# A change to a kernel

A Trainium2 kernel in raw Bass. Each change is traced through the code before it is run; then its result is given, and at the end why.

## The kernel

This version passes the check below.

~~~python
from contextlib import ExitStack
import concourse.bass as bass
from concourse import mybir
F32 = mybir.dt.float32
F32R = mybir.dt.float32r
I32 = mybir.dt.int32
ALU = mybir.AluOpType
ACT = mybir.ActivationFunctionType
AX_X = mybir.AxisListType.X
P = 128
BANK = 512
NEG_INF = -1e30
def cond_resid_kernel(nc, x, fside, shared_gate, prompt_type, Wg, Wu, Wd, Sg, Su, Sd, W1, b1, v, out):
    B, S, D = x.shape
    E, _, F = Wg.shape
    A = W1.shape[1]
    KD = D // P
    NT = S // BANK
    NJ = S // P
    NEXP = E + 1
    TILES = 4
    STEPS = NEXP * F // (P * TILES)
    HALVES = F // (P * TILES)
    UNITS = TILES * NT
    UB = STEPS * UNITS
    SLOT = 2
    NSLOT = TILES // SLOT
    SW = SLOT * P
    LAG = 2
    HS = LAG
    LAST = UNITS + UNITS // 2
    JB = BANK // D
    NB = NJ // JB
    BUSY_BEFORE_X, BUSY_BEFORE_W = 9, 16
    PIECE = 2
    XA = D + 4
    x_dram = x.rearrange("b (h j p) d -> b h p j d", p=P, j=PIECE)
    out_dram = out.rearrange("b (h j p) d -> b h p j d", p=P, j=PIECE)
    with ExitStack() as ctx:
        def sb(name, shape, dt=F32):
            return ctx.enter_context(nc.sbuf_tensor(name, shape, dt))
        def bank(name):
            return ctx.enter_context(nc.psum_tensor(name, [P, BANK], F32))
        def sem(name):
            return ctx.enter_context(nc.semaphore(name))
        x_nat = sb("x_nat", [P, B, NJ, D])
        xT = sb("xT", [P, B, KD, S])
        xT_hi = sb("xT_hi", [P, B, KD, S], F32R)
        xT_lo = sb("xT_lo", [P, B, KD, S], F32R)
        raw_gu = sb("raw_gu", [P, NSLOT, 2 * KD, SW])
        raw_d = sb("raw_d", [P, NSLOT, SLOT, D])
        wgu_hi = sb("wgu_hi", [P, TILES, 2 * KD, P], F32R)
        wgu_lo = sb("wgu_lo", [P, TILES, 2 * KD, P], F32R)
        wd_hi = sb("wd_hi", [P, TILES, D], F32R)
        wd_lo = sb("wd_lo", [P, TILES, D], F32R)
        gate_silu = sb("gate_silu", [P, 2, BANK])
        h = sb("h", [P, 2, BANK])
        h_hi = sb("h_hi", [P, HS, BANK], F32R)
        h_lo = sb("h_lo", [P, HS, BANK], F32R)
        probs = sb("probs", [P, B, E])
        sg = sb("sg", [P, B])
        sg_rest = sb("sg_rest", [P, B])
        gates = sb("gates", [P, B, NEXP, HALVES])
        ptype_i = sb("ptype_i", [P, B], I32)
        ptype = sb("ptype", [P, B])
        is_pre = sb("is_pre", [P, B])
        is_post = sb("is_post", [P, B])
        w_before = sb("w_before", [P, B])
        w_after = sb("w_after", [P, B])
        w_self = sb("w_self", [P, B])
        f_before = sb("f_before", [P, B])
        f_after = sb("f_after", [P, B])
        f_self = sb("f_self", [P, B])
        W1_sb = sb("W1_sb", [P, KD, A])
        b1_sb = sb("b1_sb", [A, 1])
        v_sb = sb("v_sb", [A, 1])
        v_rep = sb("v_rep", [A, P])
        ones = sb("ones", [P, P])
        zero = sb("zero", [P, 1])
        warm = sb("warm", [P, 1])
        ident = sb("ident", [P, P])
        before = sb("before", [P, P])
        after = sb("after", [P, P])
        eye = sb("eye", [P, NJ, NJ])
        pos_i = sb("pos_i", [P, NJ], I32)
        pos = sb("pos", [P, NJ])
        mask = sb("mask", [P, B, P])
        blk_mask = sb("blk_mask", [NJ, B, S])
        cnt_rest = sb("cnt_rest", [P, B])
        cnt_slope = sb("cnt_slope", [P, B])
        cnt = sb("cnt", [P, B, NJ])
        attnT = sb("attnT", [A, B, S])
        score = sb("score", [P, B, S])
        score_self = sb("score_self", [P, B, S])
        max_before = sb("max_before", [P, B, S])
        qmax = sb("qmax", [P, B, S])
        score_col = sb("score_col", [P, B, NJ])
        blk_max = sb("blk_max", [P, B, NJ])
        blk_max_diag = sb("blk_max_diag", [NJ, B, NJ])
        blk_max_col = sb("blk_max_col", [NJ, B])
        e_blk = sb("e_blk", [P, B, NJ])
        e_diag = sb("e_diag", [P, B, NJ, NJ])
        carry = sb("carry", [NJ, B, S])
        blk_before, blk_after = (qmax[0:NJ, i, :].rearrange("i (j p) -> i j p", p=P) for i in range(2))
        probT = score_self[:].rearrange("p b (j q) -> p b j q", q=P)
        x1 = sb("x1", [P, B, NJ, XA])
        blk_sum = sb("blk_sum", [NJ, B, D + 1])
        den = sb("den", [P, B, NJ])
        rden = sb("rden", [P, B, NJ])
        acc = [[bank(f"acc{d}{t}") for t in range(NT)] for d in range(KD)]
        gate_ps = bank("gate_ps")
        up_ps = bank("up_ps")
        spare = [bank(f"spare{i}") for i in range(2)]
        x_loaded = [[sem(f"x_loaded{b}{i}") for i in range(NJ // PIECE)] for b in range(B)]
        gates_loaded = sem("gates_loaded")
        l1_loaded = sem("l1_loaded")
        ones_ready = sem("ones_ready")
        warm_done = sem("warm_done")
        ident_ready = sem("ident_ready")
        const_step = sem("const_step")
        gate_step = sem("gate_step")
        xT_done = sem("xT_done")
        xT_copied = sem("xT_copied")
        x_hi_done = sem("x_hi_done")
        x_split0 = sem("x_split0")
        x_hi1_done = sem("x_hi1_done")
        x_split1 = sem("x_split1")
        staged = [sem(f"staged{s}") for s in range(NSLOT)]
        g0_hi_done = sem("g0_hi_done")
        g0_split = sem("g0_split")
        gu_hi_done = sem("gu_hi_done")
        gu_split = sem("gu_split")
        d_hi_done = sem("d_hi_done")
        d_split = sem("d_split")
        gate_done = sem("gate_done")
        up_done = sem("up_done")
        silu_done = sem("silu_done")
        h_done = sem("h_done")
        h_hi_done = sem("h_hi_done")
        h_split = sem("h_split")
        down_done = sem("down_done")
        x1T_done = sem("x1T_done")
        attn_done = sem("attn_done")
        tanh_done = sem("tanh_done")
        x1_done = sem("x1_done")
        x1_copied = sem("x1_copied")
        score_done = sem("score_done")
        score_copied = sem("score_copied")
        self_copied = sem("self_copied")
        col_done = sem("col_done")
        col_ready = sem("col_ready")
        dve_l1 = sem("dve_l1")
        e_done = sem("e_done")
        carry_arg = sem("carry_arg")
        carry_done = sem("carry_done")
        prob_done = sem("prob_done")
        sum_done = sem("sum_done")
        sum_copied = sem("sum_copied")
        pool_done = sem("pool_done")
        out_done = sem("out_done")
        stored = sem("stored")
        MAXIMA = ("before0", "after0", "before", "after", "max1", "qmax", "parg")
        BLOCKS = ("blkmax", "diag", "blkcol", "earg")
        DVE_L1 = {}
        def dve_steps(b, *names):
            for name in names:
                DVE_L1[name, b] = len(DVE_L1) + 1
        HEAD = 2
        dve_steps(0, "before0", "after0", "colprod", *MAXIMA[2:], *BLOCKS, "ediag")
        dve_steps(0, *(f"{x}{j}" for j in range(HEAD) for x in ("den", "rden")))
        dve_steps(1, *BLOCKS, *MAXIMA[:4], "ediag", *MAXIMA[4:])
        dve_steps(0, *(f"{x}{j}" for j in range(HEAD, NJ) for x in ("den", "rden")))
        dve_steps(1, *(f"{x}{j}" for j in range(NJ) for x in ("den", "rden")))
        CONST_STEPS = 2 + 4 + 1 + 2 + 1 + 1 + 6 + 3 + 3 + B * (2 + 4 + 3 + 2)
        ATTN = spare
        X1 = [spare[1], spare[0]]
        SCORE = [spare, [acc[d][NT - 1] for d in range(KD)]]
        COL = spare[0][:, 0:NJ]
        SUM = [ps[0:NJ, 0:D + 1] for ps in (gate_ps, acc[0][NT - 1])]
        POOLED = [up_ps, gate_ps, *(acc[d][0] for d in range(KD))]
        block = ctx.enter_context(nc.Block())
        @block.sync
        def _(sp):
            def load_x(b, t):
                n = NJ // PIECE // NT
                for i in range(t * n, (t + 1) * n):
                    sp.dma_start(x_nat[:, b, i * PIECE:(i + 1) * PIECE, :], x_dram[b, i]).then_inc(x_loaded[b][i], 16)
            def load_slot(s, g, u, d, f0):
                for n, w in enumerate((g, u)):
                    sp.dma_start(raw_gu[:, s, n * KD:(n + 1) * KD, :],
                                 w[:, f0:f0 + SW].rearrange("(k p) f -> p k f", p=P)).then_inc(staged[s], 16)
                sp.dma_start(raw_d[:, s, :, :],
                             d[f0:f0 + SW, :].rearrange("(j p) d -> p j d", p=P)).then_inc(staged[s], 16)
            def load_expert(g, u, d, slot0, fresh=False):
                for n in range(HALVES * NSLOT):
                    if not (fresh and n < NSLOT):
                        sp.wait_ge(d_split, (slot0 + n - NSLOT + 1) * SLOT)
                    load_slot(n % NSLOT, g, u, d, n * SW)
            per = HALVES * NSLOT
            load_x(0, 0)
            load_slot(0, Wg[0], Wu[0], Wd[0], 0)
            load_x(0, 1)
            load_slot(1, Wg[0], Wu[0], Wd[0], SW)
            for t in range(NT):
                load_x(1, t)
            sp.dma_start(ptype_i[:], prompt_type.unsqueeze(0).broadcast_to([P, B])).then_inc(l1_loaded, 16)
            sp.dma_start(W1_sb[:], W1.rearrange("(k p) a -> p k a", p=P)).then_inc(l1_loaded, 16)
            sp.dma_start(b1_sb[:], b1.unsqueeze(1)).then_inc(l1_loaded, 16)
            sp.dma_start(v_sb[:], v.unsqueeze(1)).then_inc(l1_loaded, 16)
            for n in range(NSLOT, per):
                sp.wait_ge(d_split, (n - NSLOT + 1) * SLOT)
                load_slot(n % NSLOT, Wg[0], Wu[0], Wd[0], n * SW)
            with sp.Fori(1, E) as e:
                load_expert(Wg[e], Wu[e], Wd[e], e * per)
            load_expert(Sg, Su, Sd, E * per)
            with sp.Fori(0, E) as e:
                load_expert(Wg[e], Wu[e], Wd[e], e * per + NEXP * per)
            load_expert(Sg, Su, Sd, (NEXP + E) * per)
            for b in range(B):
                for i in range(NJ // PIECE):
                    sp.wait_ge(out_done, b * NJ + (i + 1) * PIECE)
                    sp.dma_start(out_dram[b, i], x_nat[:, b, i * PIECE:(i + 1) * PIECE, :]).then_inc(stored, 16)
            sp.wait_ge(stored, 16 * B * NJ // PIECE)
        @block.gpsimd
        def _(pool):
            steps = [0]
            def const(ins):
                steps[0] += 1
                ins.then_inc(const_step, 1)
                pool.wait_ge(const_step, steps[0])
            nc.gpsimd.memset(zero[:], 0.0).then_inc(ones_ready, 1)
            nc.gpsimd.memset(ones[:], 1.0).then_inc(ones_ready, 1)
            pool.wait_ge(ones_ready, 2)
            nc.gpsimd.affine_select(out=ident[:], in_=ones[:], compare_op=ALU.is_equal, fill=0.0, base=0,
                                    pattern=[[1, P]], channel_multiplier=-1).then_inc(ident_ready, 1)
            def split_tile(f, step, first=False):
                s, j = f // SLOT, f % SLOT
                n = step * TILES + f
                if j == 0:
                    pool.wait_ge(staged[s], (step + 1) * 3 * 16)
                gu = raw_gu[:, s, :, j * P:(j + 1) * P]
                if not first:
                    pool.wait_ge(up_done, (n - TILES + 1) * NT)
                parts = (slice(0, KD), slice(KD, 2 * KD)) if first and f == 0 else (slice(0, 2 * KD),)
                for i, w in enumerate(parts):
                    hi_done, split = (g0_hi_done, g0_split) if i + 1 < len(parts) else (gu_hi_done, gu_split)
                    nc.gpsimd.tensor_tensor(wgu_hi[:, f, w, :], gu[:, w, :],
                                            zero[:, 0:1].unsqueeze(2).broadcast_to([P, w.stop - w.start, P]),
                                            ALU.add).then_inc(hi_done, 1)
                    pool.wait_ge(hi_done, n + 1)
                    nc.gpsimd.tensor_tensor(wgu_lo[:, f, w, :], gu[:, w, :], wgu_hi[:, f, w, :].bitcast(F32),
                                            ALU.subtract).then_inc(split, 1)
                if not first:
                    pool.wait_ge(down_done, (n - TILES + 1) * NT)
                nc.gpsimd.tensor_tensor(wd_hi[:, f, :], raw_d[:, s, j, :], zero[:, 0:1].broadcast_to([P, D]),
                                        ALU.add).then_inc(d_hi_done, 1)
                pool.wait_ge(d_hi_done, n + 1)
                nc.gpsimd.tensor_tensor(wd_lo[:, f, :], raw_d[:, s, j, :], wd_hi[:, f, :].bitcast(F32),
                                        ALU.subtract).then_inc(d_split, 1)
            for f in range(TILES):
                split_tile(f, 0, first=True)
            pool.wait_ge(xT_copied, 2 * KD * NT)
            for k in range(KD):
                for t in range(NT):
                    half = slice(t * BANK, (t + 1) * BANK)
                    nc.gpsimd.tensor_copy(xT_hi[:, 1, k, half], xT[:, 1, k, half]).then_inc(x_hi1_done, 1)
                    pool.wait_ge(x_hi1_done, k * NT + t + 1)
                    nc.gpsimd.tensor_tensor(xT_lo[:, 1, k, half], xT[:, 1, k, half],
                                            xT_hi[:, 1, k, half].bitcast(F32), ALU.subtract).then_inc(x_split1, 1)
            def split_steps(first, end):
                with pool.Fori(first, end) as step:
                    for f in range(TILES):
                        split_tile(f, step)
            split_steps(1, 2)
            for m, sign in ((before, 1), (after, -1)):
                const(nc.gpsimd.affine_select(out=m[:], in_=ones[:], compare_op=ALU.is_gt, fill=0.0, base=0,
                                              pattern=[[sign, P]], channel_multiplier=-sign))
            for m, sign in ((blk_before, 1), (blk_after, -1)):
                const(nc.gpsimd.memset(m, 1.0))
                const(nc.gpsimd.affine_select(out=m, in_=m, compare_op=ALU.is_gt, fill=0.0, base=0,
                                              pattern=[[sign, NJ], [0, P]], channel_multiplier=-sign))
            const(nc.gpsimd.affine_select(out=eye[:], in_=ones[:, 0:NJ * NJ].rearrange("p (i j) -> p i j", j=NJ),
                                          compare_op=ALU.is_equal, fill=0.0, base=0,
                                          pattern=[[1, NJ], [-1, NJ]], channel_multiplier=0))
            const(nc.gpsimd.iota(pos_i[:], pattern=[[P, NJ]], base=0, channel_multiplier=1))
            const(nc.gpsimd.tensor_copy(pos[:], pos_i[:]))
            const(nc.gpsimd.memset(x1[:, :, :, D:XA], 1.0))
            split_steps(2, 4)
            pool.wait_ge(l1_loaded, 4 * 16)
            const(nc.gpsimd.tensor_scalar(v_rep[:], ones[0:A, :], v_sb[:, 0:1], None, ALU.mult))
            const(nc.gpsimd.tensor_copy(ptype[:], ptype_i[:]))
            const(nc.gpsimd.tensor_scalar(is_pre[:], ptype[:], 0.0, None, ALU.is_equal))
            const(nc.gpsimd.tensor_scalar(is_post[:], ptype[:], 1.0, None, ALU.is_equal))
            const(nc.gpsimd.tensor_scalar(w_before[:], is_post[:], -1.0, 1.0, ALU.mult, ALU.add))
            const(nc.gpsimd.tensor_scalar(w_after[:], is_pre[:], -1.0, 1.0, ALU.mult, ALU.add))
            const(nc.gpsimd.tensor_tensor(w_self[:], is_pre[:], is_post[:], ALU.add))
            for flag, w in ((f_before, w_before), (f_after, w_after), (f_self, w_self)):
                const(nc.gpsimd.tensor_scalar(flag[:], w[:], 1.0, -NEG_INF, ALU.subtract, ALU.mult))
            const(nc.gpsimd.tensor_tensor(cnt_slope[:], w_before[:], w_after[:], ALU.subtract))
            const(nc.gpsimd.tensor_scalar(cnt_rest[:], w_after[:], float(S - 1), None, ALU.mult))
            const(nc.gpsimd.tensor_tensor(cnt_rest[:], cnt_rest[:], w_self[:], ALU.add))
            for b in range(B):
                split_steps(4 + 2 * b, 6 + 2 * b)
                one = slice(b, b + 1)
                const(nc.gpsimd.tensor_scalar(cnt[:, b, :], pos[:], cnt_slope[:, one], cnt_rest[:, one],
                                              ALU.mult, ALU.add))
                const(nc.gpsimd.tensor_scalar(mask[:, b, :], ident[:], w_self[:, one], None, ALU.mult))
                for m, w in ((before, w_before), (after, w_after)):
                    const(nc.gpsimd.tensor_scalar(probT[:, b, 0, :], m[:], w[:, one], None, ALU.mult))
                    const(nc.gpsimd.tensor_tensor(mask[:, b, :], mask[:, b, :], probT[:, b, 0, :], ALU.add))
                const(nc.gpsimd.tensor_scalar(blk_mask[:, b], blk_before.rearrange("i j p -> i (j p)"),
                                              w_before[0:NJ, one], None, ALU.mult))
                const(nc.gpsimd.tensor_scalar(carry[:, b], blk_after.rearrange("i j p -> i (j p)"),
                                              w_after[0:NJ, one], None, ALU.mult))
                const(nc.gpsimd.tensor_tensor(blk_mask[:, b], blk_mask[:, b], carry[:, b], ALU.add))
                for m in (mask[:, b], blk_mask[:, b]):
                    const(nc.gpsimd.tensor_scalar(m, m, 1.0, -NEG_INF, ALU.subtract, ALU.mult))
            assert steps[0] == CONST_STEPS
            split_steps(4 + 2 * B, B * STEPS)
            for b in range(B):
                pool.wait_ge(dve_l1, DVE_L1["qmax", b])
                nc.gpsimd.tensor_tensor(carry[:, b], blk_mask[:, b], qmax[0:NJ, b, :],
                                        ALU.subtract).then_inc(carry_arg, 1)
        @block.scalar
        def _(act):
            act.dma_start(probs[:], fside.unsqueeze(0).broadcast_to([P, B, E])).then_inc(gates_loaded, 16)
            act.dma_start(sg[:], shared_gate.unsqueeze(0).broadcast_to([P, B])).then_inc(gates_loaded, 16)
            act.wait_ge(ones_ready, 2)
            nc.scalar.activation(warm[:], zero[:], ACT.Silu).then_inc(warm_done, 1)
            def copy_xT(b):
                for t in range(NT):
                    for k in range(KD):
                        act.wait_ge(xT_done, (b * NT + t) * KD + k + 1)
                        nc.scalar.activation(xT[:, b, k, t * BANK:(t + 1) * BANK], acc[k][t][:],
                                             ACT.Copy).then_inc(xT_copied, 1)
            def silu(u, step):
                act.wait_ge(gate_done, step * UNITS + (u + 1))
                nc.scalar.activation(gate_silu[:, u % 2, :], gate_ps[:], ACT.Silu).then_inc(silu_done, 1)
            def tanh(b):
                for t in range(NT):
                    act.wait_ge(attn_done, b * NT + t + 1)
                    nc.scalar.activation(attnT[:, b, t * BANK:(t + 1) * BANK], ATTN[t][0:A, :], ACT.Tanh,
                                         bias=b1_sb[:, 0:1]).then_inc(tanh_done, 1)
            def copy_score(b):
                for t in range(NT):
                    half = slice(t * BANK, (t + 1) * BANK)
                    act.wait_ge(score_done, b * NT + t + 1)
                    nc.scalar.activation(score[:, b, half], SCORE[b][t][:], ACT.Copy).then_inc(score_copied, 1)
                for t in range(NT):
                    half = slice(t * BANK, (t + 1) * BANK)
                    nc.scalar.activation(score_self[:, b, half], SCORE[b][t][:], ACT.Identity,
                                         bias=f_self[:, b:b + 1]).then_inc(self_copied, 1)
            def copy_col(b):
                act.wait_ge(col_done, 1)
                nc.scalar.activation(score_col[:, b, :], COL, ACT.Copy).then_inc(col_ready, 1)
            def copy_x1(b, *banks):
                for n in banks:
                    act.wait_ge(x1_done, b * NB + n + 1)
                    nc.scalar.activation(x1[:, b, n * JB:(n + 1) * JB, 0:D],
                                         X1[n % 2][:].rearrange("p (j d) -> p j d", d=D),
                                         ACT.Copy).then_inc(x1_copied, 1)
            def exp_blocks(b):
                act.wait_ge(dve_l1, DVE_L1["earg", b])
                nc.scalar.activation(e_blk[:, b, :], e_blk[:, b, :], ACT.Exp).then_inc(e_done, 1)
            def copy_sum(b):
                act.wait_ge(sum_done, b + 1)
                nc.scalar.activation(blk_sum[:, b, :], SUM[b], ACT.Copy).then_inc(sum_copied, 1)
            def exp_carry(b):
                act.wait_ge(carry_arg, b + 1)
                act.wait_ge(dve_l1, DVE_L1["blkcol", b])
                nc.scalar.activation(carry[:, b, :], carry[:, b, :], ACT.Exp,
                                     bias=blk_max_col[:, b:b + 1]).then_inc(carry_done, 1)
            def exp_probs(b, blocks):
                act.wait_ge(dve_l1, DVE_L1["parg", b])
                act.wait_ge(col_ready, b + 1)
                for j in blocks:
                    nc.scalar.activation(probT[:, b, j, :], probT[:, b, j, :], ACT.Exp,
                                         bias=score_col[:, b, j:j + 1]).then_inc(prob_done, 1)
            copy_xT(0)
            silu(0, 0)
            copy_xT(1)
            for u in range(1, UNITS):
                silu(u, 0)
            with act.Fori(1, B * STEPS - 2) as step:
                for u in range(UNITS):
                    silu(u, step)
            for n in range(2 * UNITS):
                silu(n % UNITS, B * STEPS - 2 + n // UNITS)
                k = n - (2 * UNITS - LAST)
                if k == 0:
                    tanh(0)
                elif k == 1:
                    copy_score(0)
                elif k == 2:
                    copy_x1(0, 0, 1)
                elif k == 3:
                    copy_x1(0, 2, 3)
            exp_blocks(0)
            exp_carry(0)
            exp_probs(0, range(NJ))
            copy_sum(0)
            tanh(1)
            copy_score(1)
            copy_x1(1, 0)
            copy_col(1)
            copy_x1(1, 1, 2, 3)
            exp_blocks(1)
            copy_sum(1)
            exp_probs(1, range(HEAD))
            exp_carry(1)
            exp_probs(1, range(HEAD, NJ))
        @block.vector
        def _(dve):
            dve.wait_ge(gates_loaded, 2 * 16)
            nc.vector.tensor_scalar(sg_rest[:], sg[:], -1.0, 1.0, ALU.mult, ALU.add).then_inc(gate_step, 1)
            dve.wait_ge(gate_step, 1)
            for b in range(B):
                for n in range(HALVES):
                    nc.vector.tensor_scalar(gates[:, b, 0:E, n], probs[:, b, :], sg_rest[:, b:b + 1], None,
                                            ALU.mult).then_inc(gate_step, 1)
                    nc.vector.tensor_copy(gates[:, b, E:NEXP, n], sg[:, b:b + 1]).then_inc(gate_step, 1)
            gate_of = gates[:].rearrange("p b e n -> p (b e n)")
            for t in range(NT):
                for k in range(KD):
                    n = t * KD + k + 1
                    half = slice(t * BANK, (t + 1) * BANK)
                    dve.wait_ge(xT_copied, n)
                    nc.vector.tensor_copy(xT_hi[:, 0, k, half], xT[:, 0, k, half]).then_inc(x_hi_done, 1)
                    dve.wait_ge(x_hi_done, n)
                    nc.vector.tensor_tensor(xT_lo[:, 0, k, half], xT[:, 0, k, half],
                                            xT_hi[:, 0, k, half].bitcast(F32), ALU.subtract).then_inc(x_split0, 1)
            dve.wait_ge(gate_step, 1 + 2 * B * HALVES)
            def hidden(u, step):
                n = step * UNITS + (u + 1)
                i, s = u % 2, u % HS
                dve.wait_ge(silu_done, n)
                dve.wait_ge(up_done, n)
                nc.vector.scalar_tensor_tensor(out=h[:, i, :], in0=gate_silu[:, i, :],
                                               scalar=gate_of[:, bass.ds(step, 1)], in1=up_ps[:],
                                               op0=ALU.mult, op1=ALU.mult).then_inc(h_done, 1)
                dve.wait_ge(h_done, n)
                nc.vector.tensor_copy(h_hi[:, s, :], h[:, i, :]).then_inc(h_hi_done, 1)
                dve.wait_ge(h_hi_done, n)
                nc.vector.tensor_tensor(h_lo[:, s, :], h[:, i, :], h_hi[:, s, :].bitcast(F32),
                                        ALU.subtract).then_inc(h_split, 1)
            def residual(b):
                dve.wait_ge(down_done, (b + 1) * UB)
                for t in range(NT):
                    for k in range(KD):
                        half = slice(t * BANK, (t + 1) * BANK)
                        nc.vector.tensor_tensor(xT[:, b, k, half], acc[k][t][:], xT[:, b, k, half],
                                                ALU.add).then_inc(x1T_done, 1)
            counted = [0]
            def step_done(name, b, ins):
                counted[0] += 1
                assert DVE_L1[name, b] == counted[0]
                ins.then_inc(dve_l1, 1)
            def after_step(name, b):
                dve.wait_ge(dve_l1, DVE_L1[name, b])
            def max_ends(b):
                step_done("before0", b, nc.vector.memset(max_before[:, b, 0:1], NEG_INF))
                step_done("after0", b, nc.vector.memset(qmax[:, b, S - 1:S], NEG_INF))
            def max_scan_before(b):
                sc = score[:, b, :]
                dve.wait_ge(score_copied, NT * (b + 1))
                step_done("before", b, nc.vector.tensor_tensor_scan(
                    max_before[:, b, 1:S], sc[:, 0:S - 1], sc[:, 0:S - 1], NEG_INF, ALU.max, ALU.max))
            def max_scan_after(b):
                sc = score[:, b, :]
                step_done("after", b, nc.vector.tensor_tensor_scan(
                    qmax[:, b, S - 2::-1], sc[:, S - 1:0:-1], sc[:, S - 1:0:-1], NEG_INF, ALU.max, ALU.max))
            def max_join_before(b):
                after_step("before", b)
                dve.wait_ge(self_copied, NT * (b + 1))
                step_done("max1", b, nc.vector.scalar_tensor_tensor(
                    out=score_self[:, b, :], in0=max_before[:, b, :], scalar=f_before[:, b:b + 1],
                    in1=score_self[:, b, :], op0=ALU.add, op1=ALU.max))
            def max_join_after(b):
                after_step("max1", b)
                step_done("qmax", b, nc.vector.scalar_tensor_tensor(
                    out=qmax[:, b, :], in0=qmax[:, b, :], scalar=f_after[:, b:b + 1],
                    in1=score_self[:, b, :], op0=ALU.add, op1=ALU.max))
            def prob_args(b):
                after_step("qmax", b)
                step_done("parg", b, nc.vector.tensor_tensor(
                    probT[:, b], mask[:, b, :].unsqueeze(1).broadcast_to([P, NJ, P]),
                    qmax[:, b, :].rearrange("p (j q) -> p j q", q=P), ALU.subtract))
            def block_maxima(b):
                dve.wait_ge(score_copied, NT * (b + 1))
                step_done("blkmax", b, nc.vector.tensor_reduce(
                    blk_max[:, b, :], score[:, b, :].rearrange("p (j l) -> p j l", l=P), AX_X, ALU.max))
                after_step("blkmax", b)
                step_done("diag", b, nc.vector.tensor_tensor(
                    blk_max_diag[:, b, :], blk_max[0:NJ, b, :], ident[0:NJ, 0:NJ], ALU.mult))
                after_step("diag", b)
                step_done("blkcol", b, nc.vector.tensor_reduce(
                    blk_max_col[:, b:b + 1], blk_max_diag[:, b, :], AX_X, ALU.add))
                dve.wait_ge(col_ready, b + 1)
                step_done("earg", b, nc.vector.tensor_tensor(
                    e_blk[:, b, :], score_col[:, b, :], blk_max[:, b, :], ALU.subtract))
            def score_columns(b):
                prod = x_nat[:, b, :, 0:P]
                dve.wait_ge(score_copied, NT * (b + 1))
                step_done("colprod", b, nc.vector.tensor_tensor(
                    prod, score[:, b, :].rearrange("p (j l) -> p j l", l=P),
                    ident[:].unsqueeze(1).broadcast_to([P, NJ, P]), ALU.mult))
                after_step("colprod", b)
                nc.vector.tensor_reduce(score_col[:, b, :], prod, AX_X, ALU.add).then_inc(col_ready, 1)
            def block_weights(b):
                dve.wait_ge(e_done, b + 1)
                step_done("ediag", b, nc.vector.tensor_tensor(
                    e_diag[:, b], e_blk[:, b, :].unsqueeze(2).broadcast_to([P, NJ, NJ]), eye[:], ALU.mult))
            def finish(b, blocks):
                for j in blocks:
                    ps = POOLED[j % len(POOLED)]
                    dve.wait_ge(pool_done, b * NJ + j + 1)
                    step_done(f"den{j}", b, nc.vector.tensor_tensor(den[:, b, j:j + 1], ps[:, D:D + 1],
                                                                    cnt[:, b, j:j + 1], ALU.mult))
                    after_step(f"den{j}", b)
                    step_done(f"rden{j}", b, nc.vector.reciprocal(rden[:, b, j:j + 1], den[:, b, j:j + 1]))
                    after_step(f"rden{j}", b)
                    nc.vector.scalar_tensor_tensor(out=x_nat[:, b, j, :], in0=ps[:, 0:D],
                                                   scalar=rden[:, b, j:j + 1], in1=x1[:, b, j, 0:D],
                                                   op0=ALU.mult, op1=ALU.add).then_inc(out_done, 1)
            with dve.Fori(0, STEPS) as step:
                for u in range(UNITS):
                    hidden(u, step)
            hidden(0, STEPS)
            residual(0)
            for u in range(1, UNITS):
                hidden(u, STEPS)
            with dve.Fori(STEPS + 1, B * STEPS - 2) as step:
                for u in range(UNITS):
                    hidden(u, step)
            dve.wait_ge(const_step, CONST_STEPS)
            for n in range(2 * UNITS):
                if n == 2 * UNITS - 1:
                    block_weights(0)
                hidden(n % UNITS, B * STEPS - 2 + n // UNITS)
                k = n - (2 * UNITS - LAST)
                if k == 1:
                    max_ends(0)
                elif k == 2:
                    score_columns(0)
                elif k == 3:
                    max_scan_before(0)
                elif k == 4:
                    max_scan_after(0)
                elif k == 5:
                    max_join_before(0)
                elif k == 6:
                    max_join_after(0)
                elif k == 7:
                    prob_args(0)
                elif k == 8:
                    block_maxima(0)
            residual(1)
            finish(0, range(HEAD))
            block_maxima(1)
            max_ends(1)
            max_scan_before(1)
            max_scan_after(1)
            block_weights(1)
            max_join_before(1)
            max_join_after(1)
            prob_args(1)
            finish(0, range(HEAD, NJ))
            finish(1, range(NJ))
        @block.tensor
        def _(pe):
            def transpose_x(b, *halves):
                n = NJ // NT
                for t in halves:
                    for k in range(KD):
                        if b:
                            pe.wait_ge(xT_copied, ((b - 1) * NT + t) * KD + k + 1)
                        for j in range(n):
                            if k == 0 and j % PIECE == 0:
                                pe.wait_ge(x_loaded[b][(t * n + j) // PIECE], 16)
                            last = nc.tensor.transpose(acc[k][t][:, j * P:(j + 1) * P],
                                                       x_nat[:, b, t * n + j, k * P:(k + 1) * P], ident[:])
                        last.then_inc(xT_done, 1)
            def keep_busy(n):
                for _ in range(n):
                    nc.tensor.transpose(spare[0][:, 0:P], ident[:], ident[:])
            def three_pass(ps, w_hi, w_lo, a_hi, a_lo, start, stop, lo_ready=None):
                nc.tensor.matmul(ps, w_hi, a_hi, start=start, stop=False)
                nc.tensor.matmul(ps, w_lo, a_hi, start=False, stop=False)
                if lo_ready is not None:
                    pe.wait_ge(*lo_ready)
                return nc.tensor.matmul(ps, w_hi, a_lo, start=False, stop=stop)
            def project(ps, w0, b, u, first=False):
                f, t = u // NT, u % NT
                half = slice(t * BANK, (t + 1) * BANK)
                for k in range(KD):
                    if first:
                        pe.wait_ge(x_hi_done, k + 1)
                    mm = three_pass(ps[:], wgu_hi[:, f, w0 + k, :], wgu_lo[:, f, w0 + k, :],
                                    xT_hi[:, b, k, half], xT_lo[:, b, k, half], k == 0, k == KD - 1,
                                    (x_split0, k + 1) if first else None)
                return mm
            def gate(b, u, step, first=False):
                if first:
                    pe.wait_ge(g0_split, 1)
                elif u % NT == 0:
                    pe.wait_ge(gu_split, step * TILES + (u // NT + 1))
                if not first:
                    pe.wait_ge(silu_done, step * UNITS + u)
                project(gate_ps, 0, b, u, first).then_inc(gate_done, 1)
            def up(b, u, step, first=False):
                if first:
                    pe.wait_ge(gu_split, 1)
                else:
                    pe.wait_ge(h_done, step * UNITS + u)
                project(up_ps, KD, b, u).then_inc(up_done, 1)
            def down(u, step, start=False, stop=False):
                f, t = u // NT, u % NT
                if t == 0:
                    pe.wait_ge(d_split, step * TILES + (f + 1))
                pe.wait_ge(h_split, step * UNITS + (u + 1))
                for d in range(KD):
                    cols = slice(d * P, (d + 1) * P)
                    mm = three_pass(acc[d][t][:], wd_hi[:, f, cols], wd_lo[:, f, cols],
                                    h_hi[:, u % HS, :], h_lo[:, u % HS, :], start, stop)
                mm.then_inc(down_done, 1)
            def unit(b, u, step):
                gate(b, u, step)
                down((u - LAG) % UNITS, step if u >= LAG else step - 1)
                up(b, u, step)
            def attn(b):
                for t in range(NT):
                    pe.wait_ge(x1T_done, (b * NT + t + 1) * KD)
                    for k in range(KD):
                        mm = nc.tensor.matmul(ATTN[t][0:A, :], W1_sb[:, k, :],
                                              xT[:, b, k, t * BANK:(t + 1) * BANK], start=k == 0, stop=k == KD - 1)
                    mm.then_inc(attn_done, 1)
            def score_row(b):
                for t in range(NT):
                    pe.wait_ge(tanh_done, b * NT + t + 1)
                    nc.tensor.matmul(SCORE[b][t][:], v_rep[:], attnT[:, b, t * BANK:(t + 1) * BANK],
                                     start=True, stop=True).then_inc(score_done, 1)
            def score_cols(b):
                for j in range(NJ):
                    mm = nc.tensor.matmul(COL[:, j:j + 1], attnT[:, b, j * P:(j + 1) * P], v_sb[:, 0:1],
                                          start=True, stop=True)
                mm.then_inc(col_done, 1)
            def transpose_x1(b, *banks):
                for n in banks:
                    if n >= 2:
                        pe.wait_ge(x1_copied, b * NB + n - 1)
                    for j in range(JB):
                        for k in range(KD):
                            tok = (n * JB + j) * P
                            mm = nc.tensor.transpose(X1[n % 2][:, j * D + k * P:j * D + (k + 1) * P],
                                                     xT[:, b, k, tok:tok + P], ident[:])
                    mm.then_inc(x1_done, 1)
            def block_sums(b):
                pe.wait_ge(dve_l1, DVE_L1["ediag", b])
                pe.wait_ge(x1_copied, NB * (b + 1))
                for j in range(NJ):
                    mm = nc.tensor.matmul(SUM[b], e_diag[:, b, j, :], x1[:, b, j, 0:D + 1],
                                          start=j == 0, stop=j == NJ - 1)
                mm.then_inc(sum_done, 1)
            def pooled(b, blocks):
                for j in blocks:
                    n = b * NJ + j
                    if n >= len(POOLED):
                        pe.wait_ge(out_done, n - len(POOLED) + 1)
                    pe.wait_ge(prob_done, n + 1)
                    nc.tensor.matmul(POOLED[j % len(POOLED)][:, 0:D + 1], probT[:, b, j, :], x1[:, b, j, 0:D + 1],
                                     start=True, stop=False)
                pe.wait_ge(sum_copied, b + 1)
                pe.wait_ge(carry_done, b + 1)
                for j in blocks:
                    nc.tensor.matmul(POOLED[j % len(POOLED)][:, 0:D + 1], carry[:, b, j * P:(j + 1) * P],
                                     blk_sum[:, b, :], start=False, stop=True).then_inc(pool_done, 1)
            pe.wait_ge(ident_ready, 1)
            keep_busy(BUSY_BEFORE_X)
            transpose_x(0, 0)
            keep_busy(BUSY_BEFORE_W)
            gate(0, 0, 0, first=True)
            transpose_x(0, 1)
            up(0, 0, 0, first=True)
            transpose_x(1, *range(NT))
            pe.wait_ge(x_split0, KD * NT)
            gate(0, 1, 0)
            up(0, 1, 0)
            for b in range(B):
                s0 = b * STEPS
                for u in range(LAG, 2 * LAG):
                    gate(b, u, s0)
                    if b == 0:
                        pe.wait_ge(xT_copied, B * KD * NT)
                    else:
                        pe.wait_ge(x1T_done, KD * (u - LAG + 1))
                    down(u - LAG, s0, start=True)
                    up(b, u, s0)
                steps = STEPS - 1 if b + 1 < B else STEPS - 2
                with pe.Fori(s0, s0 + steps) as step:
                    for u in range(2 * LAG, UNITS):
                        unit(b, u, step)
                    for u in range(2 * LAG):
                        unit(b, u, step + 1)
                if b + 1 < B:
                    last = s0 + STEPS - 1
                    for u in range(2 * LAG, UNITS):
                        unit(b, u, last)
                    pe.wait_ge(x_split1, KD * NT)
                    for u in range(LAG):
                        gate(b + 1, u, last + 1)
                        down(UNITS - LAG + u, last, stop=True)
                        up(b + 1, u, last + 1)
            pe.wait_ge(const_step, CONST_STEPS)
            for k in range(LAST):
                n = B * UB - LAST + k
                unit(1, n % UNITS, n // UNITS)
                if k == 0:
                    attn(0)
                elif k == 1:
                    score_row(0)
                elif k == 2:
                    pe.wait_ge(score_copied, NT)
                    pe.wait_ge(self_copied, NT)
                    transpose_x1(0, 0, 1)
                elif k == 3:
                    transpose_x1(0, 2, 3)
            down(UNITS - 2, B * STEPS - 1, stop=True)
            block_sums(0)
            down(UNITS - 1, B * STEPS - 1, stop=True)
            pe.wait_ge(sum_copied, 1)
            pooled(0, range(HEAD))
            attn(1)
            pooled(0, range(HEAD, HEAD + 1))
            score_row(1)
            transpose_x1(1, 0)
            score_cols(1)
            pooled(0, range(HEAD + 1, len(POOLED)))
            pe.wait_ge(col_ready, 2)
            transpose_x1(1, 1, 2, 3)
            pooled(0, range(len(POOLED), len(POOLED) + HEAD))
            pe.wait_ge(self_copied, B * NT)
            block_sums(1)
            pooled(0, range(len(POOLED) + HEAD, NJ))
            for j in range(0, NJ, HEAD):
                pooled(1, range(j, j + HEAD))
_INS = ["x", "fside_Bx8_0", "condB_sharedgateprob", "itok_B_0_2", "L0_cond_Wg", "L0_cond_Wu", "L0_cond_Wd",
        "L0_cond_Sg", "L0_cond_Su", "L0_cond_Sd", "L1_cond_W1", "L1_cond_b1", "L1_cond_v"]
def kernel(**inputs):
    import numpy as np
    import concourse.bacc as bacc
    from concourse.bass_utils import run_bass_kernel_spmd
    nc = bacc.Bacc("TRN2", target_bir_lowering=False, num_devices=1)
    arrays, args = {}, []
    for name in _INS:
        a = np.ascontiguousarray(inputs[name])
        arrays[f"in_{name}"] = a
        args.append(nc.dram_tensor(f"in_{name}", a.shape, mybir.dt.from_np(a.dtype), kind="ExternalInput").ap())
    args.append(nc.dram_tensor("out_x", inputs["x"].shape, F32, kind="ExternalOutput").ap())
    cond_resid_kernel(nc, *args)
    return run_bass_kernel_spmd(nc, [arrays], core_ids=[0]).results[0]["out_x"]
~~~

## The check

Each version is built for the chip and then run in the instruction-level simulator with its race detector on. The run must end, and the outputs must be finite and agree with the reference within bounds. A version can fail by a data race, a semaphore race, a deadlock, NaN or inf, wrong values, a read of memory that it has not written, or a refusal by the build. The simulator fills memory that was never written with NaN and refuses most reads of bytes that still belong to an earlier tile.

## Change 1, to the kernel above

~~~diff
--- before.py
+++ after.py
@@ -72,9 +72,9 @@
         f_after = sb("f_after", [P, B])
         f_self = sb("f_self", [P, B])
         W1_sb = sb("W1_sb", [P, KD, A])
-        b1_sb = sb("b1_sb", [A, 1])
-        v_sb = sb("v_sb", [A, 1])
-        v_rep = sb("v_rep", [A, P])
+        b1_sb = sb("b1_sb", [NT * A, 1])
+        v_sb = sb("v_sb", [NT * A, 1])
+        v_rep = sb("v_rep", [NT * A, P])
         ones = sb("ones", [P, P])
         zero = sb("zero", [P, 1])
         warm = sb("warm", [P, 1])
@@ -89,7 +89,7 @@
         cnt_rest = sb("cnt_rest", [P, B])
         cnt_slope = sb("cnt_slope", [P, B])
         cnt = sb("cnt", [P, B, NJ])
-        attnT = sb("attnT", [A, B, S])
+        attnT = sb("attnT", [NT * A, B, BANK])
         score = sb("score", [P, B, S])
         score_self = sb("score_self", [P, B, S])
         max_before = sb("max_before", [P, B, S])
@@ -172,7 +172,7 @@
         dve_steps(0, *(f"{x}{j}" for j in range(HEAD, NJ) for x in ("den", "rden")))
         dve_steps(1, *(f"{x}{j}" for j in range(NJ) for x in ("den", "rden")))
         CONST_STEPS = 2 + 4 + 1 + 2 + 1 + 1 + 6 + 3 + 3 + B * (2 + 4 + 3 + 2)
-        ATTN = spare
+        ATTN = spare[0][0:NT * A, :]
         X1 = [spare[1], spare[0]]
         SCORE = [spare, [acc[d][NT - 1] for d in range(KD)]]
         COL = spare[0][:, 0:NJ]
@@ -205,8 +205,9 @@
                 load_x(1, t)
             sp.dma_start(ptype_i[:], prompt_type.unsqueeze(0).broadcast_to([P, B])).then_inc(l1_loaded, 16)
             sp.dma_start(W1_sb[:], W1.rearrange("(k p) a -> p k a", p=P)).then_inc(l1_loaded, 16)
-            sp.dma_start(b1_sb[:], b1.unsqueeze(1)).then_inc(l1_loaded, 16)
-            sp.dma_start(v_sb[:], v.unsqueeze(1)).then_inc(l1_loaded, 16)
+            for t in range(NT):
+                sp.dma_start(b1_sb[t * A:(t + 1) * A, :], b1.unsqueeze(1)).then_inc(l1_loaded, 16)
+                sp.dma_start(v_sb[t * A:(t + 1) * A, :], v.unsqueeze(1)).then_inc(l1_loaded, 16)
             for n in range(NSLOT, per):
                 sp.wait_ge(d_split, (n - NSLOT + 1) * SLOT)
                 load_slot(n % NSLOT, Wg[0], Wu[0], Wd[0], n * SW)
@@ -286,8 +287,8 @@
             const(nc.gpsimd.tensor_copy(pos[:], pos_i[:]))
             const(nc.gpsimd.memset(x1[:, :, :, D:XA], 1.0))
             split_steps(2, 4)
-            pool.wait_ge(l1_loaded, 4 * 16)
-            const(nc.gpsimd.tensor_scalar(v_rep[:], ones[0:A, :], v_sb[:, 0:1], None, ALU.mult))
+            pool.wait_ge(l1_loaded, (2 + 2 * NT) * 16)
+            const(nc.gpsimd.tensor_scalar(v_rep[:], ones[0:NT * A, :], v_sb[:, 0:1], None, ALU.mult))
             const(nc.gpsimd.tensor_copy(ptype[:], ptype_i[:]))
             const(nc.gpsimd.tensor_scalar(is_pre[:], ptype[:], 0.0, None, ALU.is_equal))
             const(nc.gpsimd.tensor_scalar(is_post[:], ptype[:], 1.0, None, ALU.is_equal))
@@ -337,10 +338,8 @@
                 act.wait_ge(gate_done, step * UNITS + (u + 1))
                 nc.scalar.activation(gate_silu[:, u % 2, :], gate_ps[:], ACT.Silu).then_inc(silu_done, 1)
             def tanh(b):
-                for t in range(NT):
-                    act.wait_ge(attn_done, b * NT + t + 1)
-                    nc.scalar.activation(attnT[:, b, t * BANK:(t + 1) * BANK], ATTN[t][0:A, :], ACT.Tanh,
-                                         bias=b1_sb[:, 0:1]).then_inc(tanh_done, 1)
+                act.wait_ge(attn_done, b + 1)
+                nc.scalar.activation(attnT[:, b, :], ATTN, ACT.Tanh, bias=b1_sb[:, 0:1]).then_inc(tanh_done, 1)
             def copy_score(b):
                 for t in range(NT):
                     half = slice(t * BANK, (t + 1) * BANK)
@@ -628,20 +627,22 @@
                 down((u - LAG) % UNITS, step if u >= LAG else step - 1)
                 up(b, u, step)
             def attn(b):
+                for k in range(KD):
+                    for t in range(NT):
+                        mm = nc.tensor.matmul(ATTN[t * A:(t + 1) * A, :], W1_sb[:, k, :],
+                                              xT[:, b, k, t * BANK:(t + 1) * BANK], start=k == 0, stop=k == KD - 1)
+                mm.then_inc(attn_done, 1)
+            def score_row(b):
+                pe.wait_ge(tanh_done, b + 1)
                 for t in range(NT):
-                    pe.wait_ge(x1T_done, (b * NT + t + 1) * KD)
-                    for k in range(KD):
-                        mm = nc.tensor.matmul(ATTN[t][0:A, :], W1_sb[:, k, :],
-                                              xT[:, b, k, t * BANK:(t + 1) * BANK], start=k == 0, stop=k == KD - 1)
-                    mm.then_inc(attn_done, 1)
-            def score_row(b):
-                for t in range(NT):
-                    pe.wait_ge(tanh_done, b * NT + t + 1)
-                    nc.tensor.matmul(SCORE[b][t][:], v_rep[:], attnT[:, b, t * BANK:(t + 1) * BANK],
+                    a = slice(t * A, (t + 1) * A)
+                    nc.tensor.matmul(SCORE[b][t][:], v_rep[a, :], attnT[a, b, :],
                                      start=True, stop=True).then_inc(score_done, 1)
             def score_cols(b):
                 for j in range(NJ):
-                    mm = nc.tensor.matmul(COL[:, j:j + 1], attnT[:, b, j * P:(j + 1) * P], v_sb[:, 0:1],
+                    t, i = j // (NJ // NT), j % (NJ // NT)
+                    a = slice(t * A, (t + 1) * A)
+                    mm = nc.tensor.matmul(COL[:, j:j + 1], attnT[a, b, i * P:(i + 1) * P], v_sb[a, 0:1],
                                           start=True, stop=True)
                 mm.then_inc(col_done, 1)
             def transpose_x1(b, *banks):
@@ -729,6 +730,7 @@
             down(UNITS - 1, B * STEPS - 1, stop=True)
             pe.wait_ge(sum_copied, 1)
             pooled(0, range(HEAD))
+            pe.wait_ge(x1T_done, B * KD * NT)
             attn(1)
             pooled(0, range(HEAD, HEAD + 1))
             score_row(1)
~~~

### Trace

1. Hunks in order.
 - `b1_sb`, `v_sb`, `v_rep` grow from A to NT*A partitions.
 - `attnT` goes from [A, B, S] to [NT*A, B, BANK].
 - `ATTN` goes from two banks to `spare[0][0:NT * A, :]`.
 - `b1` and `v` are loaded once per t on `l1_loaded`.
 - The Pool wait goes to (2 + 2*NT)*16, and `v_rep` is built on NT*A partitions.
 - `tanh` is one activation on `attn_done >= b + 1`.
 - `attn` loses its `x1T_done` waits, runs k outside t, and increments once.
 - `score_row` waits `tanh_done >= b + 1` and slices operands at `a`.
 - `score_cols` slices at `a` as well.
 - `pe.wait_ge(x1T_done, B * KD * NT)` is added before `attn(1)`.

2. Shapes. The eight PSUM banks are KD*NT + 2 + 2 = 8, so KD*NT = 4, which agrees with KD = 2, NT = 2, S = 1024, NJ = 8, JB = 2, NB = 4. A is not printed. The stacking needs 2A <= 128 and an operand start at 32 or 64, so A = 64 is the natural reading. With A = 64 the new tiles are 128 partitions. `attnT` shrinks from 8 KiB to 4 KiB per partition, and the others keep their bytes. Space closes.

3. Do the loads cover both halves before use? DMAs on `l1_loaded` are ptype, W1, b1 twice, v twice: 6*16 = 96. Pool waits (2 + 4)*16 = 96, the full total, so no partial count from overlapping DMAs can satisfy it. `v_rep` then reads `v_sb[0:128]` and `ones[0:128]`, both written. PE waits `const_step >= CONST_STEPS` before `attn(0)`, after Pool's wait. Scalar reads `b1_sb` only after `attn_done`, which follows that. The const count is unchanged: one `v_rep` instruction as before. Closed.

4. Is `xT` final when `attn` reads it? For b = 0 the removed waits asked for 2 and 4. PE already waited `x1T_done >= KD * (u - LAG + 1)` in the b = 1 prologue: u = 2 gives 2, u = 3 gives 4. All four residual(0) writes are therefore done. For b = 1 the new wait is 2*2*2 = 8, all of residual(1). That wait also covers `acc[*][1]`, rewritten by `score_row(1)`, and `acc[0][0]`, rewritten by the next `pooled`. Closed by the added line.

5. Do the two `attn` groups spoil each other in one bank? The order is (k0,t0), (k0,t1), (k1,t0), (k1,t1). Outputs are partitions 0-63 and 64-127 of `spare[0]`. The Trainium skill's PSUM page says a `first_mm` clears the bank only on the quadrants it writes, and that groups in different quadrants are independent. So t1's start clears quadrants 2 and 3 only, and k1,t0 still adds. The stationary operand is [128, 64] and the output start 64 is a legal column tile. Different column tiles may access one bank at the same time on disjoint partitions. The increment sits on the last matmul, and matmuls complete in program order. Closed.

6. Semaphore values. `attn_done` is 1 then 2, and tanh waits 1 then 2. `tanh_done` is 1 then 2, and `score_row` waits 1 then 2. `score_done` still gains 2 per b, as `copy_score` needs. Scalar's order `tanh(0)`, `copy_score(0)`, `copy_x1` matches PE's k = 0..3. No cycle appears.

7. Reuse of `spare[0]` and `spare[1]`.
 - `score_row(0)` overwrites `spare[0]` after `tanh_done >= 1`.
 - `transpose_x1(0, 0, 1)` follows `score_copied` and `self_copied` of 2.
 - `attn(1)` writes `spare[0]`, last read by `copy_x1` bank 3; `block_sums(0)` waited `x1_copied >= 4`.
 - `transpose_x1(1, 0)` writes `spare[1]`, last read by `copy_x1` bank 2, covered by the same wait.
 - `score_cols(1)` writes `spare[0]` after `tanh_done >= 2`.
 - `transpose_x1(1, 1)` follows `col_ready >= 2`.
 All ordered against Scalar.

8. Data mapping. For t = 1, `attnT[64:128, b, :]` holds tokens 512..1023. In `score_cols`, j = 0..3 gives t = 0 and i = 0..3; j = 4 gives t = 1, i = 0; j = 7 gives i = 3. Token offset t*512 + i*128 = j*128. Values would be right. Stationary and moving operands start on the same partition, 0 or 64, in both functions.

9. Do row tiles now meet in a bank? A contraction over 64 partitions starting at 0 uses row tile 0; starting at 64, row tile 64. In `score_row` the t = 0 matmul writes `SCORE[b][0]` and t = 1 writes `SCORE[b][1]`. For b = 0 these are `spare[0]` and `spare[1]`, for b = 1 `acc[0][1]` and `acc[1][1]`: separate banks. That closes for `score_row`.

10. `score_cols(1)` is different. `COL = spare[0][:, 0:NJ]`, and every j writes `COL[:, j:j + 1]` on all 128 partitions. The j = 3 matmul reads `attnT[0:64]`, row tile 0, and writes column 3. The next PE instruction, j = 4, reads `attnT[64:128]`, row tile 64, and writes column 4 of the same bank and quadrants. No wait stands between them; only the last carries `then_inc(col_done, 1)`. Before the change every j read `attnT` from partition 0, so all eight used one row tile.

11. Does queue order protect that pair? Matmuls complete in program order, but the Trainium skill's PSUM page states that different row tiles may not access one bank at the same time and that software must synchronise them. It records an error at four or more columns and silently wrong sums at one or two. Disjoint columns do not help, because collisions go by bank and quadrant. The tensor engine page has tiles with different row groups run concurrently, a few ns apart. So j = 3 and j = 4 are an unordered bank conflict. The pair occurs on every run, since the loop is static.

12. Ranking. Loads, `xT` order, counts, accumulation bits and bank reuse against Scalar all closed. One fault remains: the j = 3 / j = 4 pair in `score_cols(1)` on `spare[0]`. It should be reported as a PSUM bank conflict between two TensorE writes, if the detector follows row tiles. A detector that orders all PE writes by queue would let the version pass, since the values in step 8 are right. The forecast is a data race.

Verdict before the run: it fails with a data race (chance of passing: 34 in 100).

### Result

The version failed with a data race.

~~~text
PsumBankConflict: PSUM bank conflict (core 0): PE WRITE(spare0) and the earlier PE WRITE(spare0) both use PSUM bank 6, partitions 0-31, and nothing orders them: the earlier instruction is PE instruction #5291 and engine PE is only synchronized with PE instructions through #5279. PSUM collision: two Tensor Engine matmuls from different row tiles (stationary operands at SBUF partitions 0 and 64, tiling mode 64x128) write the same PSUM bank quadrant (partitions 0-127 and 0-127) without ordering. The PE array runs different row tiles of one tiling mode concurrently; on trn2 this is NRT error 1004 (PSUM_COLLISION) at 4 or more fp32 columns per matmul and silently wrong sums at 1-2 columns.
Prior Instruction I-2555 :  PE Matmult out=[dt.float32@spare0_set+3:[[512, 128], [1, 1]]] in=[dt.float32@v_sb_set:[[1, 64], [1, 1]], dt.float32@attnT_set+896:[[1024, 64], [1, 128]]] start_tensor_calc=True stop_tensor_calc=True tile_size=(64, 128) tile_position=(0, 0) 
Current Instruction I-2556 :  PE Matmult out=[dt.float32@spare0_set+4:[[512, 128], [1, 1]]] in=[dt.float32@v_sb_set+64:[[1, 64], [1, 1]], dt.float32@attnT_set+66048:[[1024, 64], [1, 128]]] start_tensor_calc=True stop_tensor_calc=True tile_size=(64, 128) tile_position=(64, 0) 
~~~

## Trying a fix

Steps 10 and 11 found this fault: in `score_cols(1)` the prior I-2555 is j = 3 (`spare0_set+3`, `v_sb_set`, tile position (0, 0)) and the current I-2556 is j = 4 (`spare0_set+4`, `v_sb_set+64`, (64, 0)). A completion wait between the two halves must supply the missing order.

~~~diff
--- before.py
+++ after.py
@@ -351,5 +351,5 @@
                                          bias=f_self[:, b:b + 1]).then_inc(self_copied, 1)
             def copy_col(b):
-                act.wait_ge(col_done, 1)
+                act.wait_ge(col_done, NT)
                 nc.scalar.activation(score_col[:, b, :], COL, ACT.Copy).then_inc(col_ready, 1)
             def copy_x1(b, *banks):
@@ -642,8 +642,11 @@
                 for j in range(NJ):
                     t, i = j // (NJ // NT), j % (NJ // NT)
+                    if t > 0 and i == 0:
+                        pe.wait_ge(col_done, t)
                     a = slice(t * A, (t + 1) * A)
                     mm = nc.tensor.matmul(COL[:, j:j + 1], attnT[a, b, i * P:(i + 1) * P], v_sb[a, 0:1],
                                           start=True, stop=True)
-                mm.then_inc(col_done, 1)
+                    if i == NJ // NT - 1:
+                        mm.then_inc(col_done, 1)
             def transpose_x1(b, *banks):
                 for n in banks:
~~~

The increment on j = 3 completes after the four matmuls of row tile 0, and PE waits for it before j = 4. The second increment comes after that wait, so neither count races. `copy_col` now needs 2, the full total, because `score_cols` is called only for b = 1. `score_row` keeps its two row tiles in separate banks. The remaining risk is a fault after I-2556 that the stop hid; the later bank waits look unchanged and sufficient. Chance of passing: 92 in 100.

The patched version passed the check.

The run confirms that one completion wait between j = 3 and j = 4, with `copy_col` raised to NT, is enough for the check; the patched version was not run on a chip. It cures the fault: the conflicting writes are now ordered and the stacked layout stays. The printed code shows no second place to mend.

## Why change 1 failed

The deciding rule is in the Trainium skill's PSUM page: TensorE writes from different row tiles may not access one bank at the same time, and software must order them. What protected these lines before the change was that `attnT` and `v_sb` always started at partition 0, so all eight matmuls used one row tile. A chip could give wrong values too, since these matmuls write one column each; this kernel's chip behaviour is not run.

The trace in hindsight. Steps 10 and 11 decided it and hold. Step 2 inferred "A = 64" from unprinted inputs; the message confirms it. Step 12 left open whether "the detector follows row tiles"; it does.

To carry over. When a change makes matmuls read their operands at different SBUF start partitions, as the two stacked token halves do here, list for each PSUM bank and quadrant the row tile of every matmul that writes it. Where different row tiles of one tiling mode write the same bank and quadrant, even in disjoint columns, something beyond queue order, such as a completion wait, must order them, or the pair must be avoided, for instance with separate banks or one row tile.
